# A change to a kernel

A Trainium2 kernel in raw Bass. Each change is traced through the code before it is run; then its result is given, and at the end why.

## The inputs

The reference program's inputs, by name, type and shape:

~~~text
L0_attn_states: float32 [4, 1024, 256]
L0_attn_Wq: float32 [256, 1024]
L0_attn_bq: float32 [1024]
L0_attn_Wk: float32 [256, 1024]
L0_attn_bk: float32 [1024]
L0_attn_Wv: float32 [256, 1024]
L0_attn_bv: float32 [1024]
L0_attn_Wo: float32 [1024, 256]
L0_attn_bo: float32 [256]
L0_ffn_wqkv: float32 [2, 256, 1536]
L0_ffn_q_scale: float32 [2, 64]
L0_ffn_k_scale: float32 [2, 64]
L0_ffn_wo: float32 [2, 512, 256]
L0_ffn_ln_g: float32 [2, 256]
L0_ffn_ln_b: float32 [2, 256]
L0_ffn_w1: float32 [2, 256, 1364]
L0_ffn_b1: float32 [2, 1364]
L0_ffn_w2: float32 [2, 682, 256]
L0_ffn_b2: float32 [2, 256]
L0_c: float32 [4, 256]
L0_wmod: float32 [256, 1536]
~~~

## The kernel

This version passes the check below. Parts that the changes do not touch are left out, as marked.

~~~python
import numpy as np
import concourse.bass as bass
from concourse import mybir
from contextlib import ExitStack
F32 = mybir.dt.float32
F32R = mybir.dt.float32r
F16 = mybir.dt.float16
ALU = mybir.AluOpType
ACT = mybir.ActivationFunctionType
AX = mybir.AxisListType
ds = bass.ds
P = 128
B, S, D = 4, 1024, 256
KT = D // P
NT = B * S // P
TB = S // P
H, DH = 16, 64
HP = H // 2
CH = 512
NC = S // CH
CT = CH // P
EPS = 1e-5
SCORE_SCALE = DH ** -0.5
SCORE_SHIFT = 3.0
VW = 2 * DH + 2
MASKED = -1.0e30
CREDIT = 4
def at(n):
    return n + CREDIT
def hold(eng, tick, *waits):
    for sem, value in waits:
        eng.wait_ge(sem, value)
    eng.sem_inc(tick, 1)
# ... lines 34 to 38 left out
    def sb(self, name, shape, dt=F32):
        return self.ctx.enter_context(self.nc.sbuf_tensor(name, shape, dt))
    def ps(self, name, shape, dt=F32):
# ... lines 42 to 48 left out
def variance_steps(dve, chain, n, st, mean2, tmp, var, var_ready):
    dve.tensor_tensor(tmp[:, 0, :], st[:, :, 1], st[:, :, 4], ALU.subtract).then_inc(chain, 1)
    dve.tensor_tensor(tmp[:, 1, :], st[:, :, 2], st[:, :, 5], ALU.add).then_inc(chain, 1)
    dve.tensor_tensor(mean2, st[:, :, 1], st[:, :, 4], ALU.add).then_inc(chain, 1)
    dve.wait_ge(chain, n + 2)
    dve.tensor_tensor(tmp[:, 2, :], tmp[:, 0, :], tmp[:, 0, :], ALU.mult).then_inc(chain, 1)
    dve.tensor_scalar(tmp[:, 3, :], tmp[:, 1, :], 1.0 / D, EPS, ALU.mult, ALU.add).then_inc(chain, 1)
    dve.wait_ge(chain, n + 5)
    dve.scalar_tensor_tensor(var, tmp[:, 2, :], 0.25, tmp[:, 3, :], ALU.mult, ALU.add).then_inc(var_ready, 1)
    return n + 5
def phase_modulation_and_norm1(nc, io, scr, keep):
    with ExitStack() as ctx:
# ... lines 61 to 72 left out
        full = a.sb("n1_full", [P, NC, KT, CH])
# ... lines 74 to 85 left out
        with nc.Block() as block:
# ... lines 87 to 106 left out
            def _(act):
# ... lines 108 to 110 left out
                act.activation(silu[:, 0], cT[:], ACT.Exp, scale=-1.0).then_inc(exp_done, 1)
# ... lines 112 to 114 left out
                with act.Fori(0, B) as b:
                    for c in range(NC):
                        hold(act, tick, (t_done, b * NC + c + 1), (lo_done, at(b * NC + c - 1)))
                        for k in range(KT):
                            step = act.activation(full[:, c, k, :], ps_t[c][:, k, :], ACT.Identity,
                                                  scale=modT[:, KT + k, ds(b, 1)], bias=modT[:, k, ds(b, 1)])
                        step.then_inc(full_done, 1)
                        hold(act, tick, (out_hi[c], 16 * b + 16))
                        for k in range(KT):
                            step = act.activation(hi[:, c, k, :], ps_t[c][:, k, :], ACT.Identity,
                                                  scale=modT[:, KT + k, ds(b, 1)], bias=modT[:, k, ds(b, 1)])
                        step.then_inc(hi_done, 1)
            @block.vector
            def _(dve):
                dve.sem_inc(lo_done, CREDIT)
                def modulation_rows(b):
                    dve.wait_ge(row_mm, b + 1)
                    dve.tensor_copy(modB[:, b, 0:D], ps_row[:, 0, 0:D]).then_inc(row_ev, 1)
                    dve.tensor_scalar(modB[:, b, D:2 * D], ps_row[:, 0, D:2 * D], 1.0, None, ALU.add).then_inc(row_ev, 1)
                    if b:
                        dve.wait_ge(row_ev, 6 * b)
                    dve.tensor_scalar(gate[:, 0, 0:D], ps_row[:, 1, 0:D], 0.0, 2.0, ALU.is_ge, ALU.mult).then_inc(row_ev, 1)
                    dve.tensor_scalar(gate[:, 2, 0:D], ps_row[:, 1, 0:D], -1.0, 0.25, ALU.mult, ALU.max).then_inc(row_ev, 1)
# ... lines 138 to 140 left out
                    dve.scalar_tensor_tensor(modB[:, b, 2 * D:3 * D], gate[:, 0, 0:D], -1.0, gate[:, 1, 0:D],
                                             ALU.add, ALU.mult).then_inc(row_ev, 1)
                dve.wait_ge(exp_done, 1)
                dve.tensor_scalar(silu[:, 1], silu[:, 0], 1.0, None, ALU.add).then_inc(silu_done, 1)
# ... lines 145 to 147 left out
                dve.tensor_tensor(silu[:, 3], silu[:, 2], cT[:], ALU.mult).then_inc(silu_done, 1)
                dve.wait_ge(silu_done, 3)
                for k in range(KT):
                    dve.tensor_copy(silu_rows[:, k], silu[:, 3, k].unsqueeze(2).broadcast_to([P, B, P])).then_inc(silu_bc, 1)
# ... lines 152 to 157 left out
                dve.wait_ge(bn, NT)
# ... lines 159 to 162 left out
                dve.tensor_scalar(modT[:, 2:4, :], ps_mod[:, 2:4, :], 1.0, None, ALU.add).then_inc(mod_ev, 1)
                dve.tensor_scalar(gate[:, 0, 0:8], ps_mod[:, 4:6, :].rearrange("p a b -> p (a b)"), 0.0, 2.0,
                                  ALU.is_ge, ALU.mult).then_inc(mod_ev, 1)
                dve.tensor_scalar(gate[:, 2, 0:8], ps_mod[:, 4:6, :].rearrange("p a b -> p (a b)"), -1.0, 0.25,
                                  ALU.mult, ALU.max).then_inc(mod_ev, 1)
# ... lines 168 to 171 left out
                dve.scalar_tensor_tensor(modT[:, 4:6, :].rearrange("p a b -> p (a b)"), gate[:, 0, 0:8], -1.0,
                                         gate[:, 1, 0:8], ALU.add, ALU.mult).then_inc(mod_ev, 1)
# ... lines 174 to 176 left out
                dve.scalar_tensor_tensor(col[:, 4, :], col[:, 0, :], -0.5, col[:, 3, :], ALU.mult,
                                         ALU.mult).then_inc(norm_ready, 1)
# ... lines 179 to 188 left out
                with dve.Fori(0, B) as b:
                    for c in range(NC):
                        dve.wait_ge(hi_done, at(b * NC + c + 1))
                        dve.wait_ge(out_lo[c], 16 * b + 16)
                        dve.tensor_tensor(lo[:, c], full[:, c], f32(hi[:, c]), ALU.subtract).then_inc(lo_done, 1)
# ... lines 194 to 232 left out
def phase_attention(nc, io, scr, keep):
    with ExitStack() as ctx:
# ... lines 235 to 238 left out
        bias = a.sb("at_bias", [P, 3, HP])
# ... lines 240 to 260 left out
        ps_s = [a.ps(f"at_ps_s{i}", [P, 2, CH]) for i in range(2)]
# ... lines 262 to 274 left out
        with nc.Block() as block:
            @block.sync
            def _(sp):
# ... lines 278 to 287 left out
                sp.dma_start(bias[:], io["b_vqk"]).then_inc(ld_const, 16)
# ... lines 289 to 305 left out
            def _(pool):
                pool.sem_inc(pj_lo, CREDIT)
                pool.memset(shift[:], SCORE_SHIFT).then_inc(const_done, 1)
                for i in range(2):
                    pool.memset(v[i][:, :, :, DH:DH + 2], 1.0).then_inc(const_done, 1)
# ... lines 311 to 324 left out
            def _(dve):
# ... lines 326 to 330 left out
                def low_values(n, dst):
                    dve.wait_ge(vt_mm, 2 * n + 2)
                    dve.tensor_copy(v[dst][:, :, :, DH + 2:VW], ps_m16[0]).then_inc(vt_lo, 1)
                def normalise(n, count):
                    dve.wait_ge(pv_done, at(count))
                    dve.reciprocal(rsum[:], o_view()[:, :, :, DH]).then_inc(r_done, 1)
                    dve.wait_ge(r_done, at(n + 1))
                    dve.tensor_tensor(ctx_tok[:].rearrange("p t h d -> p h t d"), o_view()[:, :, :, 0:DH],
                                      rsum[:].unsqueeze(3).broadcast_to([P, 2, CT, DH]), ALU.mult).then_inc(cx_done, 1)
# ... lines 340 to 350 left out
                with dve.Fori(0, B) as b:
# ... lines 352 to 372 left out
                    for c in range(NC):
                        for m in range(KT):
                            dve.wait_ge(y_done, at(b * NC * KT + c * KT + m + 1))
                            dve.tensor_scalar(y[:, m, :], y[:, m, :], modT[:, 2 * KT + m, ds(b, 1)], None,
                                              ALU.mult).then_inc(yg_done, 1)
# ... lines 378 to 381 left out
                        dve.tensor_tensor(xio[:, tiles, :], xio[:, tiles, :],
                                          (ps_s[1], ps_o)[c][:].rearrange("p h (t d) -> p (h t) d", d=D), ALU.add).then_inc(x1_done, 1)
            @block.scalar
            def _(act):
# ... lines 386 to 390 left out
                def project(base, i, hp, dst):
                    w, c = PROJ[i]
                    hold(act, tick, (pj_mm, at(base + i + 1)), (pj_lo, at(base + i - 1)))
                    act.activation(stage[:, i % 2, :], ps_m[i % 2][:], ACT.Tanh, bias=bias[:, w, ds(hp, 1)]).then_inc(pj_full, 1)
                    hi = vT[0] if w == V_ else qk[dst][w - 1][0]
                    act.activation(hi[:, c * CH:(c + 1) * CH], ps_m[i % 2][:], ACT.Tanh,
                                   bias=bias[:, w, ds(hp, 1)]).then_inc(pj_hi, 1)
                def high_values(n, dst):
                    act.wait_ge(vt_mm, 2 * n + 1)
                    act.activation(v[dst][:, :, :, 0:DH], ps_m16[1], ACT.Copy).then_inc(vt_hi, 1)
# ... lines 401 to 412 left out
                with act.Fori(0, B) as b:
                    with act.Fori(0, HP // 2) as j:
                        for par in range(2):
                            hp = j * 2 + par
                            it = b * HP + hp
                            for u, (qc, kt) in enumerate(UNITS):
# ... lines 419 to 421 left out
                                act.activation(probs[u % 2][:, :, off:], ps_s[u % 2][:, :, off:], ACT.Exp,
                                               bias=shift[:], scale=SCORE_SCALE).then_inc(exp_done, 1)
# ... lines 424 to 431 left out
                    for c in range(NC):
                        for m in range(KT):
# ... lines 434 to 436 left out
                            act.activation(y[:, m, :], (ps_s[1], ps_o)[c][:, m, :], ACT.Tanh, bias=bo[:, m:m + 1]).then_inc(y_done, 1)
            @block.tensor
            def _(pe):
                for s in (pv_done, pj_mm, yt_mm):
                    pe.sem_inc(s, CREDIT)
                def project(i, buf):
                    w, c = PROJ[i]
                    cols = slice(c * CH, (c + 1) * CH)
                    for k in range(KT):
                        step = three_products(pe, ps_m[i % 2][:], w_hi[:, w, k, :], w_lo[:, w, k, :],
                                              hT[:, buf, 0, k, cols], hT[:, buf, 1, k, cols], k == 0, k == KT - 1)
                    step.then_inc(pj_mm, 1)
# ... lines 449 to 576 left out
def phase_output(nc, io, scr, keep):
    with ExitStack() as ctx:
# ... lines 579 to 583 left out
        with nc.Block() as block:
# ... lines 585 to 595 left out
            def _(dve):
                for b in range(B):
                    part = h[:, b * TB:(b + 1) * TB, :]
                    gb = modB[:, b, 2 * D:3 * D].unsqueeze(1).broadcast_to([P, TB, D])
                    dve.tensor_tensor(part, part, gb, ALU.mult).then_inc(gated, 1)
                for b in range(B):
                    if b not in POOL_BATCHES:
# ... lines 603 to 605 left out
                        dve.tensor_tensor(part, part, x1[:, b * TB:(b + 1) * TB, :], ALU.add).then_inc(added, 1)
            @block.gpsimd
            def _(pool):
                for b in POOL_BATCHES:
# ... lines 610 to 612 left out
                    pool.tensor_tensor(part, part, x1[:, b * TB:(b + 1) * TB, :], ALU.add).then_inc(added_pool, 1)
L = 2
LH = 8
LP = LH // 2
INNER = LH * DH
# ... lines 618 to 621 left out
NCH = NT // CT
V_RING = 4
def phase_layers(nc, io, scr, keep):
    with ExitStack() as ctx:
# ... lines 626 to 631 left out
        rope = a.sb("ly_rope", [P, 4, TB, DH])
        rows = a.sb("ly_rows", [P, 4, DH])
        lncol = a.sb("ly_ln", [P, 2, KT])
        b1 = a.sb("ly_b1", [P, 2 * HT])
        b2 = a.sb("ly_b2", [P, D])
        prev_mask = a.sb("ly_prev_mask", [P, TB // 2, P])
        mask = a.sb("ly_mask", [P, 2, 2, P])
        carry = a.sb("ly_carry", [P, 2, TB + 1], F32R)
        shifted = a.sb("ly_shifted", [P, NT, P])
# ... lines 641 to 655 stand in the diff
        pT = a.sb("ly_probs_T", [P, 4 * P])
        on = a.sb("ly_on", [P, INNER])
        def cut(start, *shape):
            n = int(np.prod(shape))
            names = "abcd"[:len(shape)]
# ... lines 661 to 665 left out
        qT, o = cut(o + o % 2, 2, 2, LP, P)
        kT, o = cut(o, 2, LP, 2 * P)
        oT, o = cut(o, 2, LP, P)
# ... lines 669 to 681 left out
        bank = [a.ps(f"ly_ps{i}", [P, CH]) for i in range(8)]
        ps_qkv, ps_s, ps_pt, ps_misc, ps_pv = bank[0:3], bank[3:5], bank[5], bank[6], bank[7]
        wqkv = [w[:, 0:KT * 3 * INNER].rearrange("p (k n) -> p k n", k=KT) for w in (w_hi, w_lo)]
        wo = [w[:, KT * 3 * INNER:KT * 3 * INNER + LP * D].rearrange("p (k n) -> p k n", k=LP) for w in (w_hi, w_lo)]
        w1 = [w[:, 0:KT * 2 * HT * P].rearrange("p (k n) -> p k n", k=KT) for w in (w_hi, w_lo)]
        w2 = [w[:, KT * 2 * HT * P:KT * 2 * HT * P + HT * D].rearrange("p (k n) -> p k n", k=HT) for w in (w_hi, w_lo)]
        A_COLS, F_COLS = KT * 3 * INNER + LP * D, KT * 2 * HT * P + HT * D
        T_COLS = 4 * TB * DH
        qkv_cols = slice(0, KT * 3 * INNER)
        flat = sm[:].rearrange("p a b c -> p (a b c)")
        st0 = flat[:, 0:6 * NT].rearrange("p (n c) -> p n c", c=6)
        tmp0 = flat[:, 6 * NT:10 * NT].rearrange("p (c n) -> p c n", c=4)
        col0 = flat[:, 10 * NT:15 * NT].rearrange("p (c n) -> p c n", c=5)
        ld_x1 = [a.sems("ly_", f"ld_x1_{b}")[0] for b in range(B)]
        n0_bn, n0_chain, n0_var, n0_std, n0_norm, n0_xn, n0_scaled, n0_first, n0_added = a.sems(
            "ly_n0_", "bn chain var std norm xn scaled first added")
        names = ("ld_const ld_attn ld_ffn shift_in const_done zeroed "
# ... lines 699 to 711 stand in the diff
            for n in which.split():
                eng.sem_inc(s[n], CREDIT)
        def after(eng, name, n):
            eng.wait_ge(s[name], at(n))
        def nth(l, t):
            return l * NT + t
        def nth_rotated(l, t):
            return l * (NT + 1) + t
        def nth_projected(l, t):
            return l * (NT + 2) + t
        def nth_transposed(l, t):
            return l * (NT + 3) + t
        def nth_staged(l, t):
            return l * (NT + 4) + t
        def nth_scores(l, t, j):
            return l * (LP * NT + 2) + LP * t + j
        def nth_norm(l, c):
            return l * (NCH + 1) + c
        with nc.Block() as block:
            @block.sync
            def _(sp):
# ... lines 733 to 736 left out
                sp.dma_start(mask[:], io["mask"]).then_inc(s["ld_const"], 16)
# ... lines 738 to 762 left out
            def _(pool):
                start(pool, POOL_SEMS)
                pool.memset(expo[:], -0.5).then_inc(s["const_done"], 1)
                for b in range(B):
                    pool.memset(shifted[0:1, b * TB, :], 0.0).then_inc(s["zeroed"], 1)
                for part in range(2):
                    pool.memset(f32(kT[:, part, :, P:2 * P]), 0.0).then_inc(s["zeroed"], 1)
# ... lines 770 to 773 left out
                for b in range(1, B):
                    pool.wait_ge(n0_scaled, b + 1)
                    pool.tensor_tensor(x[:, b * TB:(b + 1) * TB, :], x[:, b * TB:(b + 1) * TB, :],
                                       modB[:, b, 0:D].unsqueeze(1).broadcast_to([P, TB, D]), ALU.add).then_inc(n0_added, 1)
                pool.wait_ge(n0_first, 1)
                pool.wait_ge(n0_added, B - 1)
                def carry_over(l, t, par, w):
                    n = nth_transposed(l, t)
                    hold(pool, s["tick"], (s["qkv_mm"], at(3 * nth_projected(l, t) - 3)), (s["ca_out"], at(n)))
                    pool.tensor_copy(hT[:, par, :, 1, 0], f32(carry[:, :, ds(w, 1)]).rearrange("p a b -> p (a b)")).then_inc(s["ca_in"], 1)
                    hold(pool, s["tick"], (s["h_lo"], at(n + 1)))
# ... lines 785 to 796 stand in the diff
                def inverse_deviation(l, c):
                    n = nth_norm(l, c)
                    hold(pool, s["tick"], (s["vr"], at(n + 1)), (s["nr"], at(n)))
                    pool.tensor_tensor(nrm[:, 1, :], nrm[:, 0, :], expo[:, 0:CT], ALU.pow).then_inc(s["pw2"], 1)
                with pool.Fori(0, L) as l:
                    hold(pool, s["tick"], (s["ya_done"], at(NCH * l)))
                    stage_tile(0, 0)
# ... lines 804 to 815 stand in the diff
                            t = b * TB + jj * 2 + par
                            add_rotated(l, t + 1, 0)
# ... lines 818 to 825 stand in the diff
                        pool.tensor_tensor(x[:, ds(c * CT, CT), :], x[:, ds(c * CT, CT), :],
                                           b2[:].unsqueeze(1).broadcast_to([P, CT, D]), ALU.add).then_inc(s["b2_done"], 1)
                        inverse_deviation(l, c + 1)
            @block.scalar
            def _(act):
                start(act, ACT_SEMS)
                for b in range(B):
                    tiles = slice(b * TB, (b + 1) * TB)
# ... lines 834 to 836 left out
                    for t in range(b * TB, (b + 1) * TB):
                        act.activation(x[:, t, :], x[:, t, :], ACT.Identity, scale=col0[:, 3, t:t + 1],
                                       bias=col0[:, 4, t:t + 1]).then_inc(n0_xn, 1)
                act.wait_ge(s["ld_const"], 32)
                act.wait_ge(s["zeroed"], B + 4)
                def split_weights(n, ld, ld_n, cols):
                    hold(act, s["tick"], (s[ld], ld_n))
                    for i in range(2):
                        part = slice(i * cols // 2, (i + 1) * cols // 2)
                        act.activation(w_hi[:, part], raw[:, part], ACT.Copy).then_inc(s["w_hi_done"], 1)
                def stream_hi(l, t, par):
                    n = nth_transposed(l, t)
                    hold(act, s["tick"], (s["xT_mm"], at(n + 1)), (s["qkv_mm"], at(3 * nth_projected(l, t) - 3)), (s["ca_out"], at(n - 1)))
                    act.activation(hT[:, par, 0, 0, 0:P], ps_misc[:, 0:P], ACT.Copy)
                    act.activation(hT[:, par, 0, 1, 1:P + 1], ps_misc[:, P:2 * P], ACT.Copy).then_inc(s["h_hi"], 1)
                def squares(l, t, i):
                    n = nth_projected(l, t)
                    hold(act, s["tick"], (s["qkv_mm"], at(3 * n + 2 + i)), (s["red_done"], at(2 * n + i - 1)))
                    act.activation(sq[:, i, :], ps_qkv[i][:], ACT.Square, scale=(1 / QK_SCALE, 1.0)[i]).then_inc(s["sq_done"], 1)
                def qk_hi(l, t, par, i):
                    hold(act, s["tick"], (s["qkT_mm"], at(2 * nth_rotated(l, t) + i + 1)))
                    if i == 0:
                        act.activation(qT[:, par, 0], ps_misc[:].rearrange("p (j q) -> p j q", j=LP), ACT.Copy).then_inc(s["qkT_hi"], 1)
                    else:
                        act.activation(kT[:, 0, :, par * P:(par + 1) * P], ps_qkv[2][:].rearrange("p (j q) -> p j q", j=LP),
                                       ACT.Copy).then_inc(s["qkT_hi"], 1)
                def copy_values(l, t, slot):
# ... lines 864 to 873 stand in the diff
                    if j == 2:
                        after(act, "pv_mm", LP * g + j)
                    after(act, "pt_mm", LP * g + j + 1)
                    act.activation(pT[:], ps_pt[:], ACT.Copy).then_inc(s["pt_done"], 1)
                def out_hi(g):
                    hold(act, s["tick"], (s["oT_mm"], at(g + 1)), (s["wo_mm"], at(g)))
                    act.activation(oT[:, 0].rearrange("p j q -> p (j q)"), ps_pv[:], ACT.Copy).then_inc(s["o_hi"], 1)
                def chunk_full(l, c):
                    n = nth_norm(l, c)
                    hold(act, s["tick"], (s["fT_mm"], at(n + 1)), (s["f_lo"], at(n)))
                    for k in range(KT):
                        step = act.activation(ffull[:, k, :], bank[4 + k][:], ACT.Identity,
                                              scale=lncol[:, 0, k:k + 1], bias=lncol[:, 1, k:k + 1])
                    step.then_inc(s["ff_done"], 1)
                def chunk_hi(l, c, par):
                    for k in range(KT):
                        step = act.activation(fT_hi[:, par, k, :], bank[4 + k][:], ACT.Identity,
                                              scale=lncol[:, 0, k:k + 1], bias=lncol[:, 1, k:k + 1])
                    step.then_inc(s["f_hi"], 1)
                def gelu(n, i):
                    hold(act, s["tick"], (s["gu_mm"], at(2 * (n + i) + 2)), (s["uf_done"], at(n + i - 1)))
                    act.activation(gl[:, i % 2, :], bank[2 + i % 2][:], ACT.Gelu, bias=b1[:, HT + i:HT + i + 1]).then_inc(s["gl_done"], 1)
                def u_high(n, i):
                    hold(act, s["tick"], (s["uf_done"], at(n + i + 1)), (s["y_mm"], at(n)))
# ... lines 898 to 954 left out
            def _(dve):
                start(dve, DVE_SEMS)
                def scale_batch(b):
# ... lines 958 to 960 left out
                    dve.tensor_tensor(part, part, cb, ALU.mult).then_inc(n0_scaled, 1)
                    if b == 0:
                        dve.wait_ge(n0_scaled, 1)
                        dve.tensor_tensor(part, part, sb, ALU.add).then_inc(n0_first, 1)
                for b in range(B):
# ... lines 966 to 974 left out
                    dve.scalar_tensor_tensor(col0[:, 4, tiles], col0[:, 0, tiles], -0.5, col0[:, 3, tiles], ALU.mult,
                                             ALU.mult).then_inc(n0_norm, 1)
# ... lines 977 to 981 left out
                def split_weights(n, cols, i):
                    part = slice(i * cols // 2, (i + 1) * cols // 2)
                    after(dve, "w_hi_done", n + i + 1)
                    dve.tensor_tensor(w_lo[:, part], raw[:, part], f32(w_hi[:, part]), ALU.subtract).then_inc(s["w_lo_done"], 1)
                def stream_lo(l, t, par):
                    after(dve, "h_hi", nth_transposed(l, t) + 1)
                    dve.tensor_tensor(hT[:, par, 1, 0, 0:P], ps_misc[:, 0:P], f32(hT[:, par, 0, 0, 0:P]), ALU.subtract)
                    dve.tensor_tensor(hT[:, par, 1, 1, 1:P + 1], ps_misc[:, P:2 * P], f32(hT[:, par, 0, 1, 1:P + 1]),
                                      ALU.subtract).then_inc(s["h_lo"], 1)
                def squared_norms(l, t, i):
                    n = 2 * nth_projected(l, t) + i
                    after(dve, "sq_done", n + 1)
                    after(dve, "pw_done", 2 * nth_projected(l, t))
                    dve.tensor_reduce(norm2[:, i, 0, :], sq[:, i, :].rearrange("p (h d) -> p h d", d=DH), AX.X, ALU.add).then_inc(s["red_done"], 1)
                    after(dve, "red_done", n + 1)
                    dve.tensor_scalar(norm2[:, i, 1, :], norm2[:, i, 0, :], (NORM_FLOOR / (QK_SCALE, 1.0)[i]) ** 2, None,
                                      ALU.max).then_inc(s["fl_done"], 1)
                def rotate(l, t, i, z, w):
                    cos, sin = rope[:, 2 * i, w, :], rope[:, 2 * i + 1, w, :]
                    zh = z.rearrange("p (h d) -> p h d", d=DH)
                    th = rt[:, i, :].rearrange("p (h d) -> p h d", d=DH)
                    half = DH // 2
                    dve.tensor_tensor(ra[:, i, :].rearrange("p (h d) -> p h d", d=DH), zh,
                                      cos.unsqueeze(1).broadcast_to([P, LH, DH]), ALU.mult).then_inc(s["ra_done"], 1)
# ... lines 1006 to 1020 stand in the diff
                        hi, lo, src = qT[:, par, 0], qT[:, par, 1], ps_misc
                    else:
                        hi, lo, src = kT[:, 0, :, par * P:(par + 1) * P], kT[:, 1, :, par * P:(par + 1) * P], ps_qkv[2]
                    dve.tensor_tensor(lo, src[:].rearrange("p (j q) -> p j q", j=LP), f32(hi), ALU.subtract).then_inc(s["qkT_lo"], 1)
                def maxima(l, t, g, j, par):
                    if j >= 2:
# ... lines 1027 to 1037 stand in the diff
                    dve.reciprocal(rsum[:], sums[:, par, :]).then_inc(s["rc_done"], 1)
                    after(dve, "rc_done", g + 1)
                    after(dve, "pv_mm", LP * g + LP)
                    after(dve, "oT_mm", g)
                    dve.tensor_tensor(on[:].rearrange("p (h d) -> p h d", d=DH), ps_pv[:].rearrange("p (h d) -> p h d", d=DH),
                                      rsum[:].unsqueeze(2).broadcast_to([P, LH, DH]), ALU.mult).then_inc(s["on_done"], 1)
                def out_lo(g):
                    after(dve, "o_hi", g + 1)
                    dve.tensor_tensor(oT[:, 1].rearrange("p j q -> p (j q)"), ps_pv[:], f32(oT[:, 0]).rearrange("p j q -> p (j q)"),
                                      ALU.subtract).then_inc(s["o_lo"], 1)
                def chunk_statistics(l, c, step_no, where):
                    n = nth_norm(l, c)
                    if step_no == 0:
                        after(dve, "ag", CT * n)
                        for t in range(CT):
                            dve.bn_stats(st[:, t, 0:6], x[:, where * CT + t, 0:P]).then_inc(s["bn"], 1)
                            dve.bn_stats(st[:, t, 6:12], shifted[:, where * CT + t, :]).then_inc(s["bn"], 1)
                    else:
                        after(dve, "bn", 2 * CT * (n + 1))
                        after(dve, "nr", n)
                        dve.sem_inc(s["tick"], 1)
# ... lines 1059 to 1061 left out
                        dve.tensor_scalar(nrm[:, 0, :], mv[:, :, 1], EPS, None, ALU.add).then_inc(s["vr"], 1)
                def chunk_normalise(l, c, where):
                    n = nth_norm(l, c)
                    after(dve, "pw2", n + 1)
                    dve.scalar_tensor_tensor(nrm[:, 2, :], mv[:, :, 0], -1.0, nrm[:, 1, :], ALU.mult, ALU.mult).then_inc(s["nr"], 1)
                    after(dve, "nr", n + 1)
                    after(dve, "fT_mm", n)
                    for t in range(CT):
                        for k, src in enumerate((x[:, where * CT + t, 0:P], shifted[:, where * CT + t, :])):
                            step = dve.tensor_scalar(xn[:, t, k * P:(k + 1) * P], src, nrm[:, 1, t:t + 1], nrm[:, 2, t:t + 1],
                                                     ALU.mult, ALU.add)
# ... lines 1073 to 1077 left out
                def hidden_full(n, i):
                    after(dve, "gl_done", n + i + 1)
                    after(dve, "u_lo", n + i - 1)
                    dve.scalar_tensor_tensor(uf[:, i % 2, :], bank[i % 2][:], b1[:, i:i + 1], gl[:, i % 2, :],
                                             ALU.add, ALU.mult).then_inc(s["uf_done"], 1)
# ... lines 1083 to 1085 left out
                with dve.Fori(0, L) as l:
                    after(dve, "f_lo", nth_norm(l, 0))
                    split_weights(4 * l, A_COLS, 0)
                    split_weights(4 * l, A_COLS, 1)
                    stream_lo(l, 0, 0)
                    for i in range(4):
                        dve.tensor_tensor(rope[:, i], raw[:, A_COLS + i * TB * DH:A_COLS + (i + 1) * TB * DH].rearrange("p (t d) -> p t d", d=DH),
                                          rows[:, i, :].unsqueeze(1).broadcast_to([P, TB, DH]), ALU.mult).then_inc(s["rope_q"], 1)
# ... lines 1094 to 1102 stand in the diff
                    squared_norms(l, 1, 0)
                    squared_norms(l, 1, 1)
                    stream_lo(l, 2, 0)
                    after(dve, "msk", (NT // 2 + 1) * l)
                    dve.tensor_copy(mask[:, 0, 1, :], prev_mask[:, 0, :]).then_inc(s["msk"], 1)
                    after(dve, "msk", (NT // 2 + 1) * l + 1)
                    maxima(l, 0, nth(l, 0), 0, 0)
                    maxima(l, 0, nth(l, 0), 1, 0)
                    dve.sem_inc(s["tick"], 1)
                    with dve.Fori(0, B) as b, dve.Fori(0, TB // 2) as jj:
                        for par in range(2):
# ... lines 1114 to 1123 stand in the diff
                                dve.tensor_copy(mask[:, 0, 1, :], prev_mask[:, (jj + 1) % (TB // 2), :]).then_inc(s["msk"], 1)
                                after(dve, "msk", m + 1)
# ... lines 1126 to 1138 stand in the diff
                    hold(dve, s["tick"], (s["shift_in"], 128 * l + 128))
                    chunk_statistics(l, 0, 0, 0)
                    chunk_statistics(l, 0, 1, 0)
                    chunk_normalise(l, 0, 0)
                    split_weights(4 * l + 2, F_COLS, 1)
                    chunk_lo(l, 0, 0)
                    dve.sem_inc(s["tick"], 1)
                    with dve.Fori(0, NCH // 2) as cc:
                        for par in range(2):
# ... lines 1148 to 1168 left out
                            for i in range(2):
                                step = dve.tensor_tensor(x[:, ds(c * CT + 2 * i, 2), :], x[:, ds(c * CT + 2 * i, 2), :],
                                                         bank[6 + i][:].rearrange("p (t d) -> p t d", d=D), ALU.add)
                            step.then_inc(s["ya_done"], 1)
            @block.tensor
            def _(pe):
                start(pe, PE_SEMS)
                pe.wait_ge(s["zeroed"], B + 4)
                def stream_T(l, t, par):
                    after(pe, "xs_done", nth_staged(l, t) + 1)
                    after(pe, "h_lo", nth_transposed(l, t))
                    for k in range(KT):
                        step = pe.transpose(ps_misc[:, k * P:(k + 1) * P], xs[:, par, k * P:(k + 1) * P], ident[:])
                    step.then_inc(s["xT_mm"], 1)
                def project(l, t, par, i):
                    n = nth_rotated(l, t)
                    if i == 2:
                        after(pe, "ca_in", nth_transposed(l, t) + 1)
# ... lines 1187 to 1193 stand in the diff
                                              wqkv[0][:, k, cols], wqkv[1][:, k, cols], k == 0, k == KT - 1)
                    step.then_inc(s["qkv_mm"], 1)
                def qk_T(l, t, i):
                    after(pe, "add_done", 2 * nth_rotated(l, t) + i + 1)
                    for j in range(LP):
                        dst = (ps_misc, ps_qkv[2])[i]
# ... lines 1200 to 1210 stand in the diff
                    after(pe, "ex_done", LP * g + j + 1)
                    if j == 2:
                        after(pe, "pt_done", LP * g + j)
                    for slot in range(2):
                        for h in range(2):
# ... lines 1216 to 1218 left out
                def values(g, j, v_slots):
                    after(pe, "pt_done", LP * g + j + 1)
                    for h in range(2):
                        cols = slice((2 * j + h) * DH, (2 * j + h + 1) * DH)
# ... lines 1223 to 1226 left out
                def out_T(g):
                    after(pe, "on_done", g + 1)
                    for j in range(LP):
                        step = pe.transpose(ps_pv[:, j * P:(j + 1) * P], on[:, j * P:(j + 1) * P], ident[:])
                    step.then_inc(s["oT_mm"], 1)
                def project_out(g):
                    after(pe, "o_lo", g + 1)
                    for k in range(LP):
                        step = three_products(pe, ps_misc[:, 0:D], oT[:, 0, k, :], oT[:, 1, k, :], wo[0][:, k, :], wo[1][:, k, :],
                                              k == 0, k == LP - 1)
# ... lines 1237 to 1260 left out
                with pe.Fori(0, L) as l:
# ... lines 1262 to 1270 left out
                    after(pe, "qkT_lo", 2 * nth_rotated(l, 0) + 2)
                    stream_T(l, 1, 1)
                    after(pe, "h_lo", nth_transposed(l, 1) + 1)
                    for i in (2, 0, 1):
                        project(l, 1, 1, i)
# ... lines 1276 to 1278 left out
                    with pe.Fori(0, B) as b, pe.Fori(0, TB // 2) as jj:
                        for par in range(2):
                            t = b * TB + jj * 2 + par
                            g = nth(l, t)
                            this, before = (jj * 2 + par) % V_RING, (jj * 2 + par + V_RING - 1) % V_RING
                            v_slots = (this, before) if par == 0 else (before, this)
                            probs_T(g, 0)
                            scores(l, t, 2, par)
                            project(l, t + 2, par, 2)
                            values(g, 0, v_slots)
                            probs_T(g, 1)
                            project(l, t + 2, par, 0)
                            scores(l, t, 3, par)
                            probs_T(g, 2)
                            values(g, 1, v_slots)
                            after(pe, "xa_done", g)
# ... lines 1295 to 1303 stand in the diff
                            scores(l, t + 1, 0, 1 - par)
                            out_T(g)
                            scores(l, t + 1, 1, 1 - par)
# ... lines 1307 to 1313 stand in the diff
                        for par in range(2):
                            c = cc * 2 + par
                            ci = l * NCH + c
                            after(pe, "f_lo", nth_norm(l, c) + 1)
                            for i in range(3):
# ... lines 1319 to 1329 left out
def constants():
    k, q = np.arange(P)[:, None], np.arange(P)[None, :]
    return {
        "ident": np.eye(P, dtype=np.float32),
        "ident16": np.eye(P, dtype=np.float16),
        "causal16": np.where(q >= k, 0.0, -60000.0).astype(np.float16),
# ... lines 1336 to 1338 left out
def rope_tables():
    half = np.arange(0, DH, 2, dtype=np.float32)
    inv_freq = np.float32(1.0) / np.float32(10000.0) ** (half / np.float32(DH))
    t = np.arange(S, dtype=np.float32)
    freqs = np.concatenate([t[:, None] * inv_freq[None, :]] * 2, axis=-1)
    base = (half + np.float32(0.4 * DH)) / np.float32(1.4 * DH)
    power = (t - np.float32(S // 2)) / np.float32(P // 2)
    scale = base[None, :] ** power[:, None]
# ... lines 1347 to 1359 stand in the diff
    scr = {
        "hT_hi": nc.dram_tensor("hT_hi", [B, P, KT, S], F32, kind="Internal").ap(),
        "hT_lo": nc.dram_tensor("hT_lo", [B, P, KT, S], F32, kind="Internal").ap(),
        "x1": nc.dram_tensor("x1", [B, S, D], F32, kind="Internal").ap(),
    }
    with ExitStack() as ctx:
# ... lines 1366 to 1373 left out
        keep["stream"] = a.sb("stream", [P, NT, D])
        phase_layers(nc, io, scr, keep)
        phase_output(nc, io, scr, keep)
def kernel(**inputs):
# ... lines 1378 to 1380 left out
    arrays = {n.removeprefix("L0_attn_").removeprefix("L0_"): np.ascontiguousarray(v) for n, v in inputs.items()}
    arrays["cT"] = np.ascontiguousarray(arrays.pop("c").T)
    arrays["b_vqk"] = np.stack([arrays.pop(n).reshape(HP, P).T for n in ("bv", "bq", "bk")], axis=1)
    arrays["bo_col"] = np.ascontiguousarray(arrays.pop("bo").reshape(KT, P).T)
# ... lines 1385 to 1403 left out
~~~

## The check

Each version is built for the chip and then run in the instruction-level simulator with its race detector on. The run must end, and the outputs must be finite and agree with the reference within bounds. A version can fail by a data race, a semaphore race, a deadlock, NaN or inf, wrong values, a read of memory that it has not written, or a refusal by the build. The simulator fills memory that was never written with NaN and refuses most reads of bytes that still belong to an earlier tile.

## Change 1, to the kernel above

~~~diff
--- before.py
+++ after.py
@@ -641,15 +641,13 @@
         expo = a.sb("ly_expo", [P, LH])
         sq = a.sb("ly_sq", [P, 2, INNER])
         norm2 = a.sb("ly_norm2", [P, 2, 2, LH])
-        rq = a.sb("ly_rq", [P, 2, LH])
-        rk = a.sb("ly_rk", [P, LH])
-        kn = a.sb("ly_kn", [P, INNER])
+        rn = a.sb("ly_rn", [P, 2, LH])
         xs = a.sb("ly_xs", [P, 2, D])
         ra = a.sb("ly_rope_a", [P, 2, INNER])
         rt = a.sb("ly_rope_t", [P, 2, INNER])
         sm = a.sb("ly_masked", [P, 2, 2, 2 * P])
         pr = a.sb("ly_probs", [P, 2, 2, 2 * P])
-        small = a.sb("ly_small", [P, 2, 2, 2])
+        nmax = a.sb("ly_nmax", [P, 2, 2])
         sums = a.sb("ly_sums", [P, 2, LH])
         rsum = a.sb("ly_rsum", [P, LH])
         vv = a.sb("ly_values", [P, V_RING, INNER])
@@ -699,13 +697,13 @@
                  "w_hi_done w_lo_done rope_q "
                  "xT_mm qkv_mm sc_mm pt_mm pv_mm qkT_mm oT_mm wo_mm "
                  "h_hi ex_done sq_done pt_done o_hi qkT_hi v_done "
-                 "mx_done nb_done h_lo rc_done on_done red_done fl_done ra_done kn_done o_lo qkT_lo xa_done msk "
+                 "mx_done h_lo rc_done on_done red_done fl_done ra_done qn_done kn_done o_lo qkT_lo xa_done msk "
                  "ca_in ca_out pw_done add_done xs_done "
                  "warmed bn ag vr nr xnd fT_mm ff_done f_hi f_lo gu_mm gl_done uf_done u_hi u_lo y_mm ya_done pw2 b2_done tick")
         s = dict(zip(names.split(), a.sems("ly_", names)))
         PE_SEMS = "xT_mm qkv_mm sc_mm pt_mm pv_mm qkT_mm oT_mm wo_mm fT_mm gu_mm y_mm"
         ACT_SEMS = "h_hi ex_done sq_done pt_done o_hi qkT_hi v_done w_hi_done warmed ff_done f_hi gl_done"
-        DVE_SEMS = ("mx_done nb_done h_lo rc_done on_done red_done fl_done ra_done kn_done o_lo qkT_lo xa_done msk "
+        DVE_SEMS = ("mx_done h_lo rc_done on_done red_done fl_done ra_done qn_done kn_done o_lo qkT_lo xa_done msk "
                     "w_lo_done rope_q bn ag vr nr xnd f_lo uf_done u_lo ya_done")
         POOL_SEMS = "xs_done ca_in ca_out pw_done add_done u_hi pw2 b2_done"
         def start(eng, which):
@@ -785,12 +783,10 @@
                     pool.tensor_copy(carry[:, :, ds(w + 1, 1)].rearrange("p a b -> p (a b)"), f32(hT[:, par, :, 1, P])).then_inc(s["ca_out"], 1)
                 def stage_tile(par, tile):
                     pool.tensor_copy(xs[:, par, :], x[:, tile, :]).then_inc(s["xs_done"], 1)
-                def inverse_norms(l, t, par, extra=0):
-                    n = nth_rotated(l, t)
-                    hold(pool, s["tick"], (s["fl_done"], at(2 * nth_projected(l, t) + 2)), (s["kn_done"], at(n)),
-                         (s["ex_done"], at(LP * (nth(l, t) - 1) + extra)))
-                    pool.tensor_tensor(rk[:], norm2[:, 1, 1, :], expo[:], ALU.pow).then_inc(s["pw_done"], 1)
-                    pool.tensor_tensor(rq[:, par, :], norm2[:, 0, 1, :], expo[:], ALU.pow).then_inc(s["pw_done"], 1)
+                def inverse_norms(l, t):
+                    for i, used in enumerate(("qn_done", "kn_done")):
+                        hold(pool, s["tick"], (s["fl_done"], at(2 * nth_projected(l, t) + i + 1)), (s[used], at(nth_rotated(l, t))))
+                        pool.tensor_tensor(rn[:, i, :], norm2[:, i, 1, :], expo[:], ALU.pow).then_inc(s["pw_done"], 1)
                 def add_rotated(l, t, i):
                     hold(pool, s["tick"], (s["ra_done"], at(6 * nth_rotated(l, t) + 3 * i + 3)))
                     pool.tensor_tensor(ra[:, i, :], ra[:, i, :], rt[:, i, :], ALU.add).then_inc(s["add_done"], 1)
@@ -804,12 +800,12 @@
                     stage_tile(1, 1)
                     carry_over(l, 0, 0, 0)
                     stage_tile(0, 2)
-                    inverse_norms(l, 0, 0, LP)
+                    inverse_norms(l, 0)
                     add_rotated(l, 0, 0)
                     add_rotated(l, 0, 1)
                     carry_over(l, 1, 1, 1)
                     stage_tile(1, 3)
-                    inverse_norms(l, 1, 1)
+                    inverse_norms(l, 1)
                     carry_over(l, 2, 0, 2)
                     with pool.Fori(0, B) as b, pool.Fori(0, TB // 2) as jj:
                         for par in range(2):
@@ -818,8 +814,8 @@
                             add_rotated(l, t + 1, 1)
                             hold(pool, s["tick"], (s["xT_mm"], at(nth_transposed(l, t + 3))))
                             stage_tile(par, (t + 4) % NT)
+                            inverse_norms(l, t + 2)
                             carry_over(l, t + 3, 1 - par, (jj * 2 + par + 3) % TB)
-                            inverse_norms(l, t + 2, par)
                     inverse_deviation(l, 0)
                     with pool.Fori(0, NCH) as c:
                         hold(pool, s["tick"], (s["xnd"], at(nth_norm(l, c) + 1)))
@@ -864,10 +860,10 @@
                     hold(act, s["tick"], (s["qkv_mm"], at(3 * nth_projected(l, t) + 1)))
                     act.activation(vv[:, slot, :], ps_qkv[2][:], ACT.Copy).then_inc(s["v_done"], 1)
                 def exps(l, t, g, j, par):
-                    hold(act, s["tick"], (s["nb_done"], at(nth_scores(l, t, j) + 1)))
+                    hold(act, s["tick"], (s["mx_done"], at(2 * nth_scores(l, t, j) + 2)))
                     for h in range(2):
                         step = act.activation(pr[:, j % 2, h, :], sm[:, j % 2, h, :], ACT.Exp,
-                                              bias=small[:, j % 2, 1, h:h + 1], scale=rq[:, par, 2 * j + h:2 * j + h + 1],
+                                              bias=nmax[:, j % 2, h:h + 1], scale=-1.0,
                                               accum_out=sums[:, par, 2 * j + h:2 * j + h + 1])
                     step.then_inc(s["ex_done"], 1)
                 def copy_probs(g, j):
@@ -1006,15 +1002,13 @@
                     for a0, b0 in ((0, half), (half, 0)):
                         dve.tensor_tensor(th[:, :, a0:a0 + half], zh[:, :, b0:b0 + half],
                                           sin[:, a0:a0 + half].unsqueeze(1).broadcast_to([P, LH, half]), ALU.mult).then_inc(s["ra_done"], 1)
-                def rotate_q(l, t, w):
-                    rotate(l, t, 0, ps_qkv[0][:], w)
-                def rotate_k(l, t, w):
-                    after(dve, "kn_done", nth_rotated(l, t) + 1)
-                    rotate(l, t, 1, kn[:], w)
-                def normalise_keys(l, t):
-                    after(dve, "pw_done", 2 * nth_projected(l, t) + 1)
-                    dve.tensor_tensor(kn[:].rearrange("p (h d) -> p h d", d=DH), ps_qkv[1][:].rearrange("p (h d) -> p h d", d=DH),
-                                      rk[:].unsqueeze(2).broadcast_to([P, LH, DH]), ALU.mult).then_inc(s["kn_done"], 1)
+                def normalise_and_rotate(l, t, i, w):
+                    done = ("qn_done", "kn_done")[i]
+                    after(dve, "pw_done", 2 * nth_projected(l, t) + i + 1)
+                    z = ps_qkv[i][:].rearrange("p (h d) -> p h d", d=DH)
+                    dve.tensor_tensor(z, z, rn[:, i, :].unsqueeze(2).broadcast_to([P, LH, DH]), ALU.mult).then_inc(s[done], 1)
+                    after(dve, done, nth_rotated(l, t) + 1)
+                    rotate(l, t, i, ps_qkv[i][:], w)
                 def qk_lo(l, t, par, i):
                     after(dve, "qkT_hi", 2 * nth_rotated(l, t) + i + 1)
                     if i == 0:
@@ -1027,11 +1021,9 @@
                         after(dve, "ex_done", LP * g + j - 1)
                     hold(dve, s["tick"], (s["sc_mm"], at(nth_scores(l, t, j) + 1)))
                     for h in range(2):
-                        dve.tensor_tensor_reduce(sm[:, j % 2, h, :], ps_s[h][:, 0:2 * P], mask[:, par].rearrange("p a b -> p (a b)"),
-                                                 1.0, -3.0e38, ALU.add, ALU.max, small[:, j % 2, 0, h:h + 1]).then_inc(s["mx_done"], 1)
-                    after(dve, "mx_done", 2 * nth_scores(l, t, j) + 2)
-                    dve.scalar_tensor_tensor(small[:, j % 2, 1, :], small[:, j % 2, 0, :], -1.0, rq[:, par, 2 * j:2 * j + 2],
-                                             ALU.mult, ALU.mult).then_inc(s["nb_done"], 1)
+                        dve.tensor_tensor_reduce(sm[:, j % 2, h, :], ps_s[h][:, (j % 2) * 2 * P:(j % 2 + 1) * 2 * P],
+                                                 mask[:, par].rearrange("p a b -> p (a b)"),
+                                                 1.0, 3.0e38, ALU.add, ALU.min, nmax[:, j % 2, h:h + 1]).then_inc(s["mx_done"], 1)
                 def normalise_out(g, par):
                     after(dve, "ex_done", LP * g + LP)
                     after(dve, "on_done", g)
@@ -1094,9 +1086,8 @@
                     after(dve, "rope_q", 4 * l + 4)
                     squared_norms(l, 0, 0)
                     squared_norms(l, 0, 1)
-                    rotate_q(l, 0, 0)
-                    normalise_keys(l, 0)
-                    rotate_k(l, 0, 0)
+                    normalise_and_rotate(l, 0, 0, 0)
+                    normalise_and_rotate(l, 0, 1, 0)
                     qk_lo(l, 0, 0, 0)
                     qk_lo(l, 0, 0, 1)
                     stream_lo(l, 1, 1)
@@ -1114,10 +1105,9 @@
                             t = b * TB + jj * 2 + par
                             g = nth(l, t)
                             w = (jj * 2 + par + 1) % TB
-                            rotate_q(l, t + 1, w)
+                            normalise_and_rotate(l, t + 1, 0, w)
                             maxima(l, t, g, 2, par)
-                            normalise_keys(l, t + 1)
-                            rotate_k(l, t + 1, w)
+                            normalise_and_rotate(l, t + 1, 1, w)
                             if par == 1:
                                 m = (NT // 2 + 1) * l + b * (TB // 2) + jj + 1
                                 after(dve, "msk", m)
@@ -1126,13 +1116,13 @@
                             maxima(l, t, g, 3, par)
                             qk_lo(l, t + 1, 1 - par, 0)
                             qk_lo(l, t + 1, 1 - par, 1)
+                            squared_norms(l, t + 2, 0)
+                            squared_norms(l, t + 2, 1)
                             normalise_out(g, par)
                             stream_lo(l, t + 3, 1 - par)
                             maxima(l, t + 1, g + 1, 0, 1 - par)
                             out_lo(g)
-                            squared_norms(l, t + 2, 0)
                             maxima(l, t + 1, g + 1, 1, 1 - par)
-                            squared_norms(l, t + 2, 1)
                             after(dve, "wo_mm", g + 1)
                             dve.tensor_tensor(x[:, t, :], x[:, t, :], ps_misc[:, 0:D], ALU.add).then_inc(s["xa_done"], 1)
                     split_weights(4 * l + 2, F_COLS, 0)
@@ -1187,7 +1177,7 @@
                     if i == 0:
                         after(pe, "ra_done", 6 * n - 3)
                     if i == 1:
-                        after(pe, "kn_done", n)
+                        after(pe, "ra_done", 6 * n)
                     cols = slice(i * INNER, (i + 1) * INNER)
                     for k in range(KT):
                         step = three_products(pe, ps_qkv[i][:], hT[:, par, 0, k, 0:P], hT[:, par, 1, k, 0:P],
@@ -1200,11 +1190,12 @@
                         step = pe.transpose(dst[:, j * P:(j + 1) * P], ra[:, i, j * P:(j + 1) * P], ident[:])
                     step.then_inc(s["qkT_mm"], 1)
                 def scores(l, t, j, par):
-                    after(pe, "mx_done", 2 * nth_scores(l, t, j))
+                    after(pe, "mx_done", 2 * nth_scores(l, t, j) - 2)
+                    half = slice((j % 2) * 2 * P, (j % 2 + 1) * 2 * P)
                     for n, (qx, kx) in enumerate(((0, 0), (0, 1), (1, 0))):
                         for h in range(2):
                             rws = slice(h * DH, (h + 1) * DH)
-                            step = pe.matmul(ps_s[h][:, 0:2 * P], qT[rws, par, qx, j, :], kT[rws, kx, j, :], start=(n == 0),
+                            step = pe.matmul(ps_s[h][:, half], qT[rws, par, qx, j, :], kT[rws, kx, j, :], start=(n == 0),
                                              stop=(n == 2), skip_group_check=True)
                     step.then_inc(s["sc_mm"], 1)
                 def probs_T(g, j):
@@ -1295,9 +1286,9 @@
                             qk_T(l, t + 1, 0)
                             after(pe, "v_done", nth_projected(l, t + 2) + 1)
                             qk_T(l, t + 1, 1)
+                            project(l, t + 2, par, 1)
                             values(g, 2, v_slots)
                             probs_T(g, 3)
-                            project(l, t + 2, par, 1)
                             values(g, 3, v_slots)
                             after(pe, "qkT_lo", 2 * nth_rotated(l, t + 1) + 2)
                             stream_T(l, t + 3, 1 - par)
@@ -1307,7 +1298,7 @@
                             after(pe, "h_lo", nth_transposed(l, t + 3) + 1)
                             project_out(g)
                     hold(pe, s["tick"], (s["sq_done"], at(2 * (NT + 2) * (l + 1))),
-                         (s["nb_done"], at((LP * NT + 2) * (l + 1))), (s["xa_done"], at(NT * (l + 1))))
+                         (s["mx_done"], at(2 * (LP * NT + 2) * (l + 1))), (s["xa_done"], at(NT * (l + 1))))
                     chunk_T(l, 0)
                     hold(pe, s["tick"], (s["w_lo_done"], at(4 * l + 4)))
                     with pe.Fori(0, NCH // 2) as cc:
@@ -1347,13 +1338,13 @@
     scale = np.concatenate([scale, scale], axis=-1)
     sign = np.where(np.arange(DH) < DH // 2, -1.0, 1.0).astype(np.float32)
     cos, sin = np.cos(freqs), np.sin(freqs) * sign
-    tables = np.stack([cos * scale, sin * scale, cos / scale, sin / scale]).astype(np.float32)
+    tables = np.stack([-cos * scale, -sin * scale, cos / scale, sin / scale]).astype(np.float32)
     return np.ascontiguousarray(tables.reshape(4, TB, P, DH).transpose(2, 0, 1, 3).reshape(P, -1))
 def local_masks():
     q, k = np.arange(P)[:, None], np.arange(P)[None, :]
-    own = np.where(k <= q, 0.0, MASKED).astype(np.float32)
-    before = np.where(k >= q, 0.0, MASKED).astype(np.float32)
-    none = np.full((P, P), MASKED, np.float32)
+    own = np.where(k <= q, 0.0, -MASKED).astype(np.float32)
+    before = np.where(k >= q, 0.0, -MASKED).astype(np.float32)
+    none = np.full((P, P), -MASKED, np.float32)
     mask = np.stack([np.stack([own, before], axis=1), np.stack([before, own], axis=1)], axis=1)
     return {"mask": mask, "prev_mask": np.stack([none] + [before] * (TB // 2 - 1), axis=1)}
 def build(nc, io):
~~~

### Trace

1. The diff, hunk by hunk.
- SBUF: `rq`, `rk`, `kn` go and `rn [P,2,LH]` comes; `small` becomes `nmax [P,2,2]`. Space falls.
- Semaphores: `nb_done` goes, `qn_done` comes (in `DVE_SEMS`).
- Pool `inverse_norms`: two holds, one per i, on `fl_done` and `qn_done`/`kn_done`; called before `carry_over` in the loop.
- ACT `exps`: waits for `mx_done`; bias `nmax`, scale -1.0.
- DVE `normalise_and_rotate`: multiplies `ps_qkv[i]` in place (banks 0, 1), then rotates.
- DVE `maxima`: reads half `j % 2` of `ps_s[h]` (banks 3, 4), reduces with min into `nmax`.
- DVE order: both `squared_norms(t+2)` move before `normalise_out`.
- PE `project` i=1 waits for `ra_done` 6n; `project(t+2,1)` moves before `values(g,2)`.
- PE `scores`: the wait drops from 2n to 2n-2; output goes to half `j % 2`.
- PE layer-end hold uses `mx_done`.
- Tables: q cos and sin negated; masks positive.

2. Sign arithmetic. The q tables are negated, so a score arrives as -s. The mask adds 0 or +1e30. The reduce, seeded with 3.0e38 and using min, gives min(-s) = -max(s). ACT forms exp(-1·(-s) + nmax) = exp(s - max). Masked columns give exp(-1e30), which is 0. The scale formerly in `rq` is now in q through `rn[:, 0]`, applied before the rotation. Values agree.

3. `rn` and its counts. Pool writes `rn[:, i]` and increments `pw_done` in the order i = 0, 1. DVE waits for `pw_done` at 2·nth_projected + i + 1. For t=0, l=0 these are 1 and 2 (plus 4 credit). For l=1, t=0 the base is 2·34 = 68, matching 34 calls per layer (tiles 0, 1 and t+2 for t = 0..31). Overwriting needs `qn_done`/`kn_done` at nth_rotated: for t=2 it is 2, so tiles 0 and 1 are normalised. For l=1, t=0 it is 33, matching 33 rotations per layer. `norm2` is protected by `after(dve, "pw_done", 2 * nth_projected(l, t))`. These close.

4. In-place multiply in PSUM. The output is fp32, one input is PSUM and the other is SBUF, which VectorE allows. Could ACT still be reading the bank in `squares`? `pw_done` follows `fl_done`, which follows `red_done`, which follows `sq_done` for the same i. The read is over. Before the rotation there is `after(dve, done, nth_rotated(l, t) + 1)`, so the read after write is ordered.

5. PE refilling banks 0 and 1. For `project(t+2, i)`, n = l·33 + t + 2. `ra_done` 6n-3 covers the q rotation of t+1, and 6n its k rotation. With t=0, l=0 these are 9 and 12: tile 0 gave six and tile 1 gives three, then six. The last reads of both banks are covered.

6. Could the reordering deadlock? DVE now asks for `sq_done` of t+2 before `normalise_out(g)`. PE issues `project(t+2,1)` after `qk_T(t+1,1)`, whose `add_done` comes from rotations earlier in DVE order. So PE does not need `on_done` first. Pool's `inverse_norms(t+2)` needs `fl_done`, not `carry_over(t+3)`. The ACT loop order, which places `squares` against `out_hi`, is left out (898 to 954). If `squares` came after `out_hi` there would be a cycle; the printed lines do not show it.

7. `sm` and `nmax` reuse. `maxima(j)` for j ≥ 2 waits for `ex_done` LP·g + j - 1, that is the exps of j-2. For the next tile's j = 0, 1, `normalise_out(g)` has waited for `ex_done` LP·g + 4. ACT reads after `mx_done` 2n+2. Ordered. The layer-end count 2·(LP·NT+2) = 260 per layer matches 2 increments for each of 130 maxima.

8. Score bank. `ps_s[h]` is `bank[3]` or `bank[4]`, `[P, 512]` fp32: 2048 bytes per partition, exactly one PSUM bank. Half 0 is bytes 0..1023 and half 1 bytes 1024..2047 of the same bank.
Accumulation first: `start=(n == 0)` clears the written-bits of the whole bank, while data stays. Each group runs its three matmuls per h before the next group begins on PE, so no open group loses its bits. The h = 0 and h = 1 row tiles write separate banks. This closes.

9. Does anything keep PE off the bank while DVE reads the other half? Number the scores n. The old wait `2 * nth_scores` needed every earlier maxima finished. The new wait `2 * nth_scores(l, t, j) - 2` leaves out both increments of maxima n-1.
Take l=0, t=0, handing over to t+1 = 1: `scores(1,0)` is n=4 and `scores(1,1)` is n=5. PE issues `scores(l, t + 1, 0, 1 - par)`, `out_T(g)`, `scores(l, t + 1, 1, 1 - par)`. The last waits for `mx_done` at(8), meaning maxima 0..3 complete. `maxima(1,0)` brings the count to at(9) and at(10), which PE does not require.
Does `out_T` order it? It waits for `on_done` g+1, incremented in `normalise_out(g)`, which DVE issues before `stream_lo` and `maxima(l, t + 1, g + 1, 0, 1 - par)`. So it does not cover that maxima either.
DVE meanwhile needs only `sc_mm` at(5) to read `ps_s[0][:, 0:256]` and then `ps_s[1][:, 0:256]`. PE writes `ps_s[0][:, 256:512]` and `ps_s[1][:, 256:512]` for n=5, on all 128 output partitions.

10. Do disjoint columns save it? The Trainium skill's PSUM page says they do not: a TensorE write and a VectorE access to one bank and quadrant at the same time raise `PSUM_COLLISION` even at disjoint columns, and protection must be by bank and quadrant. All four quadrants are shared here. The opposite order is not enforced either: in the pair of step 9, `maxima(n-1)` waits only for `sc_mm` n, and nothing makes `scores(n)` wait for its read.

11. Is it confined to one place? `scores(t,3)` is n=3 for t=0 and waits at(4), so it does not itself wait for `maxima(t,2)`, though other PE waits between may order that pair. A middle trip, t=15, repeats step 9 with n = 64 and 65: the wait is at(128) and `maxima(16,0)` gives at(129) and at(130). The last trip, t=31, does the same with n = 128 and 129.

12. Weighing. Values, counts and the in-place normalisation close. The possible cycle of step 6 rests on hidden lines. The unordered PE write and DVE read of banks 3 and 4 follows from printed lines and recurs on each tile. The forecast is a PSUM bank conflict between `scores` and the preceding `maxima`, reported as a data race.

Verdict before the run: it fails with a data race (chance of passing: 14 in 100).

### Result

The version failed with a data race.

~~~text
PsumBankConflict: PSUM bank conflict (core 0): DVE READ(ly_ps3) and the earlier PE WRITE(ly_ps3) both use PSUM bank 3, partitions 0-31, and nothing orders them: the earlier instruction is PE instruction #12321 and engine DVE is only synchronized with PE instructions through #12316.
Prior Instruction I-5435 :  PE Matmult out=[dt.float32@ly_ps3_set+256:[[512, 128], [1, 256]]] in=[dt.float32r@ly_operands_set+3336:[[9232, 64], [1, 256]], dt.float32r@ly_operands_set+1672:[[9232, 64], [1, 128]]] start_tensor_calc=False stop_tensor_calc=True tile_size=(64, 128) tile_position=(0, 0) 
Current Instruction I-4433 : DVE TENSOR_TENSOR_REDUCE_ADD_MIN out=[dt.float32@ly_masked_set:[[1024, 128], [1, 256]], dt.float32@ly_nmax_set:[[4, 128], [1, 1]]] in=[dt.float32@ly_ps3_set:[[512, 128], [1, 256]], dt.float32@ly_mask_set:[[512, 128], [1, 256]], 300000000000000000000000000000000000000, 1] isa_opcode=174 verify=True op_name=TENSOR_TENSOR_REDUCE_ADD_MIN rd1_en=True subdim=0 shape=CustomDveShape.TTSS imm2=0.0 row=1 perf_max=0 stateful=False 
~~~

## Trying a fix

Step 9 found this. DVE's min reduce reads `ly_ps3` columns 0-255; PE #12321 writes `ly_ps3_set+256`, unordered beyond #12316. `scores` must wait through `mx_done` for maxima n-1. Its single wait line covers `ps_s[0]`, `ps_s[1]` and every call, so halves and normalisation stay.

~~~diff
--- before.py
+++ after.py
@@ -1191,5 +1191,5 @@
                     step.then_inc(s["qkT_mm"], 1)
                 def scores(l, t, j, par):
-                    after(pe, "mx_done", 2 * nth_scores(l, t, j) - 2)
+                    after(pe, "mx_done", 2 * nth_scores(l, t, j))
                     half = slice((j % 2) * 2 * P, (j % 2 + 1) * 2 * P)
                     for n, (qx, kx) in enumerate(((0, 0), (0, 1), (1, 0))):
~~~

With the full count, `scores` n starts after both reads of maxima n-1, and maxima n-1 already waits for `sc_mm` n, so PE and DVE alternate on banks 3 and 4. In the printed loop, `maxima(l, t + 1, g + 1, 0, 1 - par)` needs only PE work issued before the second score of t+1, so the wait adds no printed cycle. The left-out ACT order of `squares` and `out_hi` remains the main risk. Chance of passing: 80 in 100.

The patched version passed the check.

The run confirms that the full `mx_done` count closes the conflict on banks 3 and 4 without a deadlock in the simulator; the patched version was not run on a chip. The patch cures the fault. It gives up the overlap that the halves allowed, one score written while the previous maxima reads, so the split remains without that use.

## Why change 1 failed

The deciding rule is on the Trainium skill's PSUM page: two engines must be kept apart by bank and quadrant, even at disjoint columns. Before the change, `after(pe, "mx_done", 2 * nth_scores(l, t, j))` kept PE out until every earlier maxima was done. By that page, if the two accesses overlap in time on the chip, the run ends with status 1004 and colliding reads return wrong data.

The trace in hindsight. Steps 9 and 10 decided it: the missing two increments, then the bank rule. Both hold when recounted.

The pair worked in step 9 has par = 1, whose mask slice starts at 256, while the mask operand of the message has no offset. It is therefore not the reported pair, though the same lines leave it unordered. The reported one is likely `scores(l, 0, 1)` of the left-out prologue against `maxima(l, 0, nth(l, 0), 0, 0)`.

The possible cycle of step 6 rested on left-out ACT lines. The patched version keeps that reordering and passed, so in the simulator no such cycle exists. The in-place normalisation and sign changes of steps 2 to 5 also stand there.

To carry over. When a PSUM tile is split into halves so that TensorE can run one group ahead of a VectorE reader, check whether both halves share a 2 KiB bank and a 32-partition quadrant; if they do, the wait must still cover the previous read. The same holds for any two of TensorE, VectorE and ScalarE, whether they read or write.
